# First normalisation split between VectorE and ScalarE, input load in four parts, single-instruction one-hots, and later row copies in the attention blocks

A Trainium2 kernel in raw Bass, reviewed for correctness before it was run.

## The reference

~~~python
import numpy as np
import jax
import jax.numpy as jnp
def _softmax(x, axis=-1):
    return jax.nn.softmax(x, axis=axis)
def _gelu(x):
    return jax.nn.gelu(x, approximate=True)
def _silu(x):
    return jax.nn.silu(x)
def _sigmoid(x):
    return jax.nn.sigmoid(x)
def _layernorm(x, axis=-1, eps=1e-05):
    m = jnp.mean(x, axis=axis, keepdims=True)
    v = jnp.var(x, axis=axis, keepdims=True)
    return (x - m) / jnp.sqrt(v + eps)
def _scatter_add(tgt, idx, src, axis=0):
    return tgt.at[idx].add(src)
def _segment_sum(src, seg, n):
    return jax.ops.segment_sum(src, seg, n)
kernel_name = 'mk_adj_ffn_d2_adj_r2_28273c'
def setup_inputs(seed: int=0):
    np.random.seed(seed)
    _w = jnp.asarray
    def _rec_inputs():
        import jax
        import jax.numpy as jnp
        _gk = jax.random.key(seed)
        x = -0.0002928 + 1 * jax.random.normal(jax.random.fold_in(_gk, 1), (3327, 256), jnp.float32)
        _w = (1.0 + jnp.arange(3327, dtype=jnp.float32)) ** (-0.5)
        _w = _w / _w.mean()
        _pij = jnp.clip(0.00961827 * _w[:, None] * _w[None, :], 0.0, 1.0)
        _a = jax.random.uniform(jax.random.fold_in(_gk, 2), (3327, 3327)) < _pij
        adj = _a.astype(jnp.int32)
        return (x, adj)
    x, adj = _rec_inputs()
    def _L0_gnn_setup():
        import jax, jax.numpy as jnp
        import numpy as np
        N, D_IN, D_OUT = (4096, 256, 256)
        key = jax.random.key(seed)
        ks = jax.random.split(key, 8)
        scale_in = 1.0 / np.sqrt(D_IN)
        scale_cat = 1.0 / np.sqrt(2 * D_OUT)
        return {'x': jax.random.normal(ks[0], (N, D_IN), dtype=jnp.float32), 'adj': jax.random.randint(ks[1], (N, N), 0, 2, dtype=jnp.int32), 'W_self': jax.random.uniform(ks[2], (D_IN, D_OUT), jnp.float32, -scale_in, scale_in), 'b_self': jax.random.uniform(ks[3], (D_OUT,), jnp.float32, -scale_in, scale_in), 'W_nb': jax.random.uniform(ks[4], (D_IN, D_OUT), jnp.float32, -scale_in, scale_in), 'b_nb': jax.random.uniform(ks[5], (D_OUT,), jnp.float32, -scale_in, scale_in), 'W_comb': jax.random.uniform(ks[6], (2 * D_OUT, D_OUT), jnp.float32, -scale_cat, scale_cat), 'b_comb': jax.random.uniform(ks[7], (D_OUT,), jnp.float32, -scale_cat, scale_cat)}
    _L0_gnn_all = _L0_gnn_setup()
    _L0_gnn_in = {k: v for k, v in _L0_gnn_all.items() if k in ('W_self', 'b_self', 'W_nb', 'b_nb', 'W_comb', 'b_comb')}
    del _L0_gnn_all
    def _L0_ffn_setup():
        import jax, jax.numpy as jnp
        import numpy as np
        TOP_K = 6
        CAP_FACTOR = 2.0
        key = jax.random.key(seed)
        ks = jax.random.split(key, 9)
        B, S, D, F, E, SH = (4, 1024, 256, 128, 64, 2)
        return {'x': jax.random.normal(ks[0], (B, S, D), jnp.float32), 'router_w': jax.random.normal(ks[1], (E, D), jnp.float32) * 0.02, 'bias': jnp.zeros((E,), jnp.float32), 'shared_w_gate': jax.random.normal(ks[2], (SH, F, D), jnp.float32) * 0.02, 'shared_w_up': jax.random.normal(ks[3], (SH, F, D), jnp.float32) * 0.02, 'shared_w_down': jax.random.normal(ks[4], (SH, D, F), jnp.float32) * 0.02, 'w_gate': jax.random.normal(ks[5], (E, F, D), jnp.float32) * 0.02, 'w_up': jax.random.normal(ks[6], (E, F, D), jnp.float32) * 0.02, 'w_down': jax.random.normal(ks[7], (E, D, F), jnp.float32) * 0.02}
    _L0_ffn_all = _L0_ffn_setup()
    _L0_ffn_in = {k: v for k, v in _L0_ffn_all.items() if k in ('router_w', 'bias', 'shared_w_gate', 'shared_w_up', 'shared_w_down', 'w_gate', 'w_up', 'w_down')}
    del _L0_ffn_all
    def _L1_gnn_setup():
        import jax, jax.numpy as jnp
        import numpy as np
        N = 4096
        IN_F = 256
        OUT_F = 256
        ALPHA = 0.2
        NEG_INF = -9000000000000000.0
        key = jax.random.key(seed)
        k1, k2, k3, k4, k5 = jax.random.split(key, 5)
        x = jax.random.normal(k1, (N, IN_F), dtype=jnp.float32)
        adj = jax.random.randint(k2, (N, N), 0, 2, dtype=jnp.int32)
        W = jax.random.normal(k3, (OUT_F, IN_F), dtype=jnp.float32) / np.sqrt(IN_F)
        a1 = jax.random.normal(k4, (OUT_F,), dtype=jnp.float32) / np.sqrt(2 * OUT_F)
        a2 = jax.random.normal(k5, (OUT_F,), dtype=jnp.float32) / np.sqrt(2 * OUT_F)
        return {'x': x, 'adj': adj, 'W': W, 'a1': a1, 'a2': a2}
    _L1_gnn_all = _L1_gnn_setup()
    _L1_gnn_in = {k: v for k, v in _L1_gnn_all.items() if k in ('W', 'a1', 'a2')}
    del _L1_gnn_all
    def _L1_ffn_setup():
        import jax, jax.numpy as jnp
        import numpy as np
        B, S, D = (8, 4096, 256)
        E, DFF = (16, 256)
        CAPACITY = 2
        key = jax.random.key(seed)
        ks = jax.random.split(key, 4)
        x = jax.random.normal(ks[0], (B, S, D), dtype=jnp.float32)
        gate_weight = jax.random.normal(ks[1], (D, E), dtype=jnp.float32) * 0.006
        w1 = jax.random.normal(ks[2], (E, D, DFF), dtype=jnp.float32) * 0.02
        b1 = jnp.zeros((E, DFF), dtype=jnp.float32)
        w2 = jax.random.normal(ks[3], (E, DFF, D), dtype=jnp.float32) * 0.02
        b2 = jnp.zeros((E, D), dtype=jnp.float32)
        return {'x': x, 'gate_weight': gate_weight, 'w1': w1, 'b1': b1, 'w2': w2, 'b2': b2}
    _L1_ffn_all = _L1_ffn_setup()
    _L1_ffn_in = {k: v for k, v in _L1_ffn_all.items() if k in ('gate_weight', 'w1', 'b1', 'w2', 'b2')}
    del _L1_ffn_all
    return {'x': x, 'adj': adj, 'L0_gnn_W_self': _L0_gnn_in['W_self'], 'L0_gnn_b_self': _L0_gnn_in['b_self'], 'L0_gnn_W_nb': _L0_gnn_in['W_nb'], 'L0_gnn_b_nb': _L0_gnn_in['b_nb'], 'L0_gnn_W_comb': _L0_gnn_in['W_comb'], 'L0_gnn_b_comb': _L0_gnn_in['b_comb'], 'L0_ffn_router_w': _L0_ffn_in['router_w'], 'L0_ffn_bias': _L0_ffn_in['bias'], 'L0_ffn_shared_w_gate': _L0_ffn_in['shared_w_gate'], 'L0_ffn_shared_w_up': _L0_ffn_in['shared_w_up'], 'L0_ffn_shared_w_down': _L0_ffn_in['shared_w_down'], 'L0_ffn_w_gate': _L0_ffn_in['w_gate'], 'L0_ffn_w_up': _L0_ffn_in['w_up'], 'L0_ffn_w_down': _L0_ffn_in['w_down'], 'L1_gnn_W': _L1_gnn_in['W'], 'L1_gnn_a1': _L1_gnn_in['a1'], 'L1_gnn_a2': _L1_gnn_in['a2'], 'L1_ffn_gate_weight': _L1_ffn_in['gate_weight'], 'L1_ffn_w1': _L1_ffn_in['w1'], 'L1_ffn_b1': _L1_ffn_in['b1'], 'L1_ffn_w2': _L1_ffn_in['w2'], 'L1_ffn_b2': _L1_ffn_in['b2']}
def reference(x, adj, L0_gnn_W_self, L0_gnn_b_self, L0_gnn_W_nb, L0_gnn_b_nb, L0_gnn_W_comb, L0_gnn_b_comb, L0_ffn_router_w, L0_ffn_bias, L0_ffn_shared_w_gate, L0_ffn_shared_w_up, L0_ffn_shared_w_down, L0_ffn_w_gate, L0_ffn_w_up, L0_ffn_w_down, L1_gnn_W, L1_gnn_a1, L1_gnn_a2, L1_ffn_gate_weight, L1_ffn_w1, L1_ffn_b1, L1_ffn_w2, L1_ffn_b2):
    import jax
    import jax.numpy as jnp
    def _L0_gnn_ref(x, adj, W_self, b_self, W_nb, b_nb, W_comb, b_comb):
        import jax, jax.numpy as jnp
        import numpy as np
        N, D_IN, D_OUT = (4096, 256, 256)
        mask = (adj > 0).astype(x.dtype)
        deg = jnp.sum(mask, axis=1, keepdims=True)
        agg = mask @ x / jnp.maximum(deg, 1.0)
        self_f = x @ W_self + b_self
        nb_f = agg @ W_nb + b_nb
        combined = jnp.concatenate([self_f, nb_f], axis=-1)
        out = combined @ W_comb + b_comb
        return jax.nn.relu(out)
    def _L0_ffn_ref(x, router_w, bias, shared_w_gate, shared_w_up, shared_w_down, w_gate, w_up, w_down):
        import jax, jax.numpy as jnp
        import numpy as np
        TOP_K = 6
        CAP_FACTOR = 2.0
        B, S, D = x.shape
        E = router_w.shape[0]
        K = TOP_K
        N = B * S
        C = max(1, int(N * K * CAP_FACTOR / E))
        router_logits = jnp.einsum('bsd,ed->bse', x, router_w) + bias
        hg = jnp.einsum('bsd,efd->bsef', x, shared_w_gate)
        hu = jnp.einsum('bsd,efd->bsef', x, shared_w_up)
        shared_out = jnp.einsum('bsef,edf->bsd', jax.nn.silu(hg) * hu, shared_w_down)
        shared_out = shared_out / shared_w_gate.shape[0]
        router_probs = jax.nn.softmax(router_logits, axis=-1)
        topk_p, topk_i = jax.lax.top_k(router_probs, K)
        topk_p = topk_p / (jnp.sum(topk_p, axis=-1, keepdims=True) + 1e-09)
        x_flat = x.reshape(N, D)
        flat_e = topk_i.reshape(-1)
        flat_g = topk_p.reshape(-1)
        token_ids = jnp.repeat(jnp.arange(N), K)
        order = jnp.argsort(flat_e)
        se = flat_e[order]
        st = token_ids[order]
        sg = flat_g[order]
        M = se.shape[0]
        pos = jnp.arange(M)
        is_first = jnp.concatenate([jnp.ones((1,), bool), se[1:] != se[:-1]])
        group_starts = jax.lax.cummax(pos * is_first.astype(pos.dtype))
        slot = pos - group_starts
        valid = slot < C
        safe_slot = jnp.where(valid, slot, C)
        expert_in = jnp.zeros((E, C + 1, D), x.dtype).at[se, safe_slot].set(x_flat[st])
        expert_gate = jnp.zeros((E, C + 1), x.dtype).at[se, safe_slot].set(sg)
        expert_tok = jnp.full((E, C + 1), N, jnp.int32).at[se, safe_slot].set(st.astype(jnp.int32))
        expert_mask = jnp.zeros((E, C + 1), bool).at[se, safe_slot].set(valid)
        expert_in = expert_in[:, :C]
        expert_gate = expert_gate[:, :C]
        expert_tok = expert_tok[:, :C]
        expert_mask = expert_mask[:, :C]
        hg = jnp.einsum('ecd,efd->ecf', expert_in, w_gate)
        hu = jnp.einsum('ecd,efd->ecf', expert_in, w_up)
        expert_out = jnp.einsum('ecf,edf->ecd', jax.nn.silu(hg) * hu, w_down)
        fm = expert_mask.reshape(-1)
        dst = jnp.where(fm, expert_tok.reshape(-1), N)
        fg = jnp.where(fm, expert_gate.reshape(-1), jnp.zeros((), x.dtype))
        sparse = jax.ops.segment_sum(fg[:, None] * expert_out.reshape(-1, D), dst, num_segments=N + 1)[:N]
        return shared_out + sparse.reshape(B, S, D)
    def _L1_gnn_ref(x, adj, W, a1, a2):
        import jax, jax.numpy as jnp
        import numpy as np
        N = 4096
        IN_F = 256
        OUT_F = 256
        ALPHA = 0.2
        NEG_INF = -9000000000000000.0
        h = x @ W.T
        src = h @ a1
        dst = h @ a2
        e = jax.nn.leaky_relu(src[:, None] + dst[None, :], negative_slope=ALPHA)
        e = jnp.where(adj == 0, jnp.float32(NEG_INF), e)
        attention = jax.nn.softmax(e, axis=1)
        h_prime = attention @ h
        return h_prime
    def _L1_ffn_ref(x, gate_weight, w1, b1, w2, b2):
        import jax, jax.numpy as jnp
        import numpy as np
        B, S, D = (8, 4096, 256)
        E, DFF = (16, 256)
        CAPACITY = 2
        Bx, Sx, Dx = x.shape
        num_experts = gate_weight.shape[1]
        k = Sx // num_experts * CAPACITY
        logits = jnp.einsum('bsd,de->bse', x, gate_weight)
        affinity = jax.nn.softmax(logits, axis=-1).transpose(0, 2, 1)
        gating, index = jax.lax.top_k(affinity, k)
        x_in = jnp.take_along_axis(x[:, None, :, :], index[..., None], axis=2)
        h = jax.nn.gelu(jnp.einsum('bekd,edh->bekh', x_in, w1) + b1[None, :, None, :])
        x_e = jnp.einsum('bekh,ehd->bekd', h, w2) + b2[None, :, None, :]
        weighted = gating[..., None] * x_e
        out = jnp.zeros_like(x)
        idx_flat = index.reshape(Bx, num_experts * k)
        vals_flat = weighted.reshape(Bx, num_experts * k, Dx)
        out = out.at[jnp.arange(Bx)[:, None], idx_flat].add(vals_flat)
        return out
    x = x + _L0_gnn_ref(_layernorm(x, axis=-1), adj, L0_gnn_W_self, L0_gnn_b_self, L0_gnn_W_nb, L0_gnn_b_nb, L0_gnn_W_comb, L0_gnn_b_comb)
    x = x + _L0_ffn_ref(_layernorm(x, axis=-1)[None], L0_ffn_router_w, L0_ffn_bias, L0_ffn_shared_w_gate, L0_ffn_shared_w_up, L0_ffn_shared_w_down, L0_ffn_w_gate, L0_ffn_w_up, L0_ffn_w_down)[0]
    x = x + _L1_gnn_ref(_layernorm(x, axis=-1), adj, L1_gnn_W, L1_gnn_a1, L1_gnn_a2)
    x = x + _L1_ffn_ref(_layernorm(x, axis=-1)[None], L1_ffn_gate_weight, L1_ffn_w1, L1_ffn_b1, L1_ffn_w2, L1_ffn_b2)[0]
    return x
_drawn_inputs = setup_inputs
def setup_inputs(seed=0):
    import zlib
    import numpy as np
    out = dict(_drawn_inputs(seed))
    spreads = {'L0_ffn_bias': (0.0, 0.8), 'L1_ffn_b1': (0.0, 0.8), 'L1_ffn_b2': (0.0, 2.0)}
    factors = {'L0_gnn_b_self': 4.913,
     'L0_gnn_b_nb': 4.255,
     'L0_ffn_router_w': 8.0,
     'L0_ffn_shared_w_gate': 6.714,
     'L0_ffn_shared_w_up': 6.649,
     'L0_ffn_shared_w_down': 6.658,
     'L0_ffn_w_gate': 8.0,
     'L0_ffn_w_up': 8.0,
     'L0_ffn_w_down': 8.0,
     'L1_ffn_gate_weight': 5.337,
     'L1_ffn_w1': 8.0,
     'L1_ffn_w2': 8.0,
     'L1_gnn_a1': 5.147}
    for name, (base, spread) in spreads.items():
        noise = np.random.default_rng([zlib.crc32(name.encode()), seed]).standard_normal(out[name].shape)
        drawn = base * np.exp(spread * noise) if base else spread * noise
        out[name] = jnp.asarray(drawn.astype(out[name].dtype))
    for name, factor in factors.items():
        out[name] = (out[name] * factor).astype(out[name].dtype)
    return out
~~~

## The kernel before

This version passed the check below.

Parts that the change does not touch are left out, as marked.

~~~python
from contextlib import ExitStack
import concourse.bass as bass
from concourse import mybir
P = 128
N = 3327
D = 256
KC = D // P
T = (N + P - 1) // P
NP = T * P
PAD = N - (T - 1) * P
GT = 2
G = T // GT
GW = GT * P
EPS = 1e-5
E0, K0, SH = 64, 6, 2
CAP0 = max(1, int(N * K0 * 2.0 / E0))
B0 = (CAP0 + P - 1) // P
S0 = B0 * P
ZROW = E0 * S0
SKIP = 65536.0
E1 = 16
CAP1 = N // E1 * 2
B1 = (CAP1 + P - 1) // P
S1 = B1 * P
XW = D + E1
TOP_BIT = 29
HT = T // 2
AW = 512
ABLOCKS = [(o, min(AW, NP - o)) for o in range(0, NP, AW)]
ALPHA = 0.2
PEEL = 10
F32, F16, BF16 = mybir.dt.float32, mybir.dt.float16, mybir.dt.bfloat16
I32, U32, U8 = mybir.dt.int32, mybir.dt.uint32, mybir.dt.uint8
ALU, ACT = mybir.AluOpType, mybir.ActivationFunctionType
AX = mybir.AxisListType.X
MAXR = bass.bass_isa.ReduceOp.max
HI, ONE, LO, XSW = 0, D, D + 2, 2 * D + 2
HW = D + 4
class Chain:
    def __init__(self, eng, sem):
        self.eng, self.sem, self.n, self.loop = eng, sem, 0, None
    def inc(self, ins):
        ins.then_inc(self.sem, 1)
        self.n += 1
    def wait(self):
        if self.loop is None:
            self.eng.wait_ge(self.sem, self.n)
        else:
            i, per = self.loop
            self.eng.wait_ge(self.sem, i * per + self.n)
def pipelined(eng, n, parts, chain=None, peel=0):
    late = max(off for _, off in parts)
    early = min(off for _, off in parts)
    def step(s, base=None):
        for fn, off in parts:
# ... lines 56 to 58 left out
            elif 0 <= k < n:
                fn(k, k % 2, k < 2)
    lo, hi = late + 2 + peel, n + early
    pairs = max((hi - lo) // 2, 0)
    before = 0
# ... lines 64 to 89 left out
def cols(k, width):
    return bass.ds(k * width, width)
def bc(ap, shape, axis):
    return ap.unsqueeze(axis).broadcast_to(shape)
def build(nc, d, out, ids, nbuf, ybuf, rbuf):
    top = ExitStack()
    with top:
        def sem(name):
            return top.enter_context(nc.semaphore(name))
        def sems(name, n):
            return [sem(f"{name}{i}") for i in range(n)]
        def stage():
            ctx = ExitStack()
            return ctx, lambda name, shape, dt: ctx.enter_context(nc.sbuf_tensor(name, shape, dt))
        banks = [top.enter_context(nc.psum_tensor(f"bank{i}", [P, 512], F32)) for i in range(8)]
        _ctx, sb = stage()
        top.enter_context(_ctx)
        X = sb("X", [P, T, D], F32)
# ... lines 108 to 124 left out
        VAL = sb("VAL", [P, T, K0], F32)
        DS = sb("DS", [P, T, K0], U32)
        G6 = sb("G6", [P, T, K0], F32)
        DG = sb("DG", [P, T, K0], U32)
        SC = sb("SC", [P, 64], F32)
        m_ctx, sb = stage()
        M = sb("M", [P, T, NP], U8)
        lg_ctx, sb = stage()
        LG = sb("LG", [P, T, E0], F32)
        ctx, sb = stage()
        XS = sb("XS", [P, T, XSW], F16)
# ... lines 136 to 139 left out
        WF = sb("WF", [P, 2 * KC, D], F32)
        BF = sb("BF", [1, D], F32)
# ... lines 142 to 155 left out
        OH = [sb(f"OH{i}", [P, K0, E0], BF16) for i in range(2)]
        OHP = sb("OHP", [P, K0, E0], F32)
# ... lines 158 to 163 left out
        EI = sb("EI", [P, E0, B0], U32)
# ... lines 165 to 177 left out
        H = sb("H", [P, T, HW], F32)
        SD = sb("SD", [P, T, 2], F32)
        dcol = sb("dcol", [P, 3, T], F32)
        HS = sb("HS", [P, D + 2], F32)
# ... lines 182 to 201 left out
        PB = sb("PB", [P, NP], F32)
        QB = sb("QB", [P, NP], F32)
        MM = sb("MM", [P, 6, T], F32)
        dgn = [sb(f"dgn{i}", [P, AW // P, P], F32) for i in range(2)]
        HA = sb("HA", [P, D + 2], F32)
# ... lines 207 to 209 left out
        atp = [sb(f"atp{i}", [P, AW], F32) for i in range(2)]
        num = [sb(f"num{i}", [P, D + 2], F32) for i in range(2)]
        in2.close()
        in1.close()
        ctx.close()
        m_ctx.close()
        ctx, sb = stage()
        XR = sb("XR", [P, T, XW], F32)
        AF = sb("AF", [P, T, E1], F32)
        fxg = [sb(f"fxg{i}", [P, GT * KC, P], F32) for i in range(2)]
        fxT = [sb(f"fxT{i}", [P, KC, GW], F32) for i in range(2)]
        gw = sb("gw", [P, KC, E1], F32)
        SL = sb("SL", [P, T, E1], F32)
        SLI = sb("SLI", [P, T, E1], I32)
        LOW = sb("LOW", [P, T, E1], F32)
        HB = sb("HB", [P, T, E1], F32)
        A16 = sb("A16", [P, T, E1], BF16)
        S16 = sb("S16", [P, T, E1], BF16)
        cmp3 = sb("cmp3", [P, T, 3, E1], BF16)
        thr = sb("thr", [P, E1], I32)
        cand = sb("cand", [P, 3, E1], I32)
        digit = sb("digit", [P, 3, E1], I32)
        bitf = sb("bitf", [P, 3, E1], F32)
        stepf = sb("stepf", [P, 3, E1], F32)
        stepi = sb("stepi", [P, E1], I32)
        oh1 = [sb(f"oh1{i}", [P, E1, P], F16) for i in range(2)]
        inblock = sb("inblock", [P, T, E1, B1], F16)
        R8 = sb("R8", [P, T, E1, B1, 2], F16)
        LI = sb("LI", [P, E1, B1], F32)
        GI = sb("GI", [P, E1, B1], U32)
        SI = sb("SI", [P, E1, B1], U32)
        in1, sb = stage()
        w12 = [sb(f"w12{i}", [P, 2 * KC, D], F32) for i in range(2)]
        b1c = sb("b1c", [P, E1, KC], F32)
        b2b = sb("b2b", [P, E1, D], F32)
        gcol = [sb(f"gcol{i}", [P, B1], F32) for i in range(2)]
        fx = [sb(f"fx{i}", [P, B1, XW], F32) for i in range(2)]
        fT = [sb(f"fT{i}", [P, KC, S1], F32) for i in range(2)]
        fh = [sb(f"fh{i}", [P, KC, S1], F32) for i in range(2)]
        fy = [sb(f"fy{i}", [P, B1, D], F32) for i in range(2)]
        in1.close()
        ctx.close()
        stage_end = sem("stage_end")
        dve_done, act_done, pool_done = sem("dve_done"), sem("act_done"), sem("pool_done")
        x_in, w0_in, adj_in = sems("x_in", 2), sem("w0_in"), sems("adj_in", 2)
        consts = sem("consts")
        var_ready, std_ready = sem("var_ready"), sem("std_ready")
        fold_done, fold_copied = sem("fold_done"), sem("fold_copied")
        xs_ready, mask_ready, agg_done, agg_read = sem("xs_ready"), sem("mask_ready"), sem("agg_done"), sem("agg_read")
        sa_ready, saT_done, saT_copied, comb_done, x1_ready = (
            sem("sa_ready"), sem("saT_done"), sem("saT_copied"), sem("comb_done"), sem("x1_ready"))
        m_kept, vr_ready, sd_ready, xn_ready, xn_out = (
            sem("m_kept"), sem("vr_ready"), sem("sd_ready"), sem("xn_ready"), sems("xn_out", 2))
        x1T_done, x1T_copied, lg_done, lg_copied, oh_made, pos_done, pos_read, rows_ready = (
            sem("x1T_done"), sem("x1T_copied"), sem("lg_done"), sem("lg_copied"), sem("oh_made"), sem("pos_done"),
            sem("pos_read"), sem("rows_ready"))
        zero_ready, zero_out, ids_out, ids_in, zrow_ready = (
            sem("zero_ready"), sem("zero_out"), sem("ids_out"), sem("ids_in"), sem("zrow_ready"))
        exp_in, exp_out = sem("exp_in"), sem("exp_out")
        w1_in, xg_in, xT_done, xT_copied = sem("w1_in"), sems("xg_in", 2), sem("xT_done"), sem("xT_copied")
        hgu_done, sg_ready, acs_ready, sd_done, sd_read = (
            sem("hgu_done"), sem("sg_ready"), sem("acs_ready"), sem("sd_done"), sem("sd_read"))
        exin, exw, exwd = sems("exin", 2), sems("exw", 2), sems("exwd", 2)
        exT_done, exT_copied, exT_mid, exgu_done, exsg_ready, exac_ready, exy_done, exy_copied = (
            sem("exT_done"), sem("exT_copied"), sem("exT_mid"), sem("exgu_done"), sem("exsg_ready"), sem("exac_ready"),
            sem("exy_done"), sem("exy_copied"))
        exy_out = sems("exy_out", 2)
        y6_in, dgc_ready = sems("y6_in", 2), sem("dgc_ready")
        w2_in, va_done, va_copied, sq_sum, bound_done, bound_ready = (
            sem("w2_in"), sem("va_done"), sem("va_copied"), sem("sq_sum"), sem("bound_done"), sem("bound_ready"))
# ... lines 280 to 293 left out
            sem("aff_in"), sem("aff_out"), sem("xr_ready"), sem("xr_out"), sem("x3_out"))
        cmp_ready, cnt_done, sel1_ready, sel1_done = (
            sem("cmp_ready"), sem("cnt_done"), sem("sel1_ready"), sem("sel1_done"))
        oh_ready, oh_used, lt_done = sem("oh_ready"), sem("oh_used"), sem("lt_done")
        fw_in, fv_in, fx_in, g_kept = sems("fw_in", 2), sems("fv_in", 2), sems("fx_in", 2), sem("g_kept")
        fT_done, fT_read, fh_done, fh_ready, fy_done, fy_ready = (
            sem("fT_done"), sem("fT_read"), sem("fh_done"), sem("fh_ready"), sem("fy_done"), sem("fy_ready"))
        y_out = sem("y_out")
        block = top.enter_context(nc.Block())
        def end_stage(eng, k):
            eng.drain().then_inc(stage_end, 1)
            eng.wait_ge(stage_end, 5 * k)
        out_rows = out[0:(T - 1) * P, :].rearrange("(t p) d -> p t d", p=P)
        @block.sync
        def _(sp):
            for h in range(2):
                sp.dma_start(X[:, h * HT:(h + 1) * HT, :], d["x"][:, h * HT:(h + 1) * HT, :]).then_inc(x_in[h], 16)
            for dst, name in ((WselfT, "W_self_T"), (WnbT, "W_nb_T"), (bsn, "b_self_nb"),
                              (bcomb, "b_comb"), (rw, "router_w"), (rb, "router_b")):
                sp.dma_start(dst[tuple(slice(None) for _ in dst.shape)], d[name]).then_inc(w0_in, 16)
            for half in range(2):
                sp.dma_start(Wc[half], d["W_comb"][:, half * KC:(half + 1) * KC, :]).then_inc(w0_in, 16)
            def load_adj(k, par, first):
                for h in range(2):
                    if not (isinstance(k, int) and k < 1):
                        sp.wait_ge(mask_ready, 2 * k - 1 + h)
                    sp.dma_start(adj[h][:, :, :], d["adj"][k, :, h * HT:(h + 1) * HT, :]).then_inc(adj_in[h], 16)
            def store_xn(k, par, first):
                sp.wait_ge(xn_ready, k + 1)
                sp.dma_start(nbuf[cols(k, P), :], xnb[par][:, :, :].rearrange("p a b -> p (a b)")
                             ).then_inc(xn_out[par], 16)
            sp.wait_ge(zero_ready, 1)
            sp.dma_start(ids.rearrange("(p n) o -> p (n o)", p=P), zero[:, :]).then_inc(zero_out, 16)
            pipelined(sp, T, [(load_adj, -2), (store_xn, 2)])
            for s in xn_out:
                sp.wait_ge(s, 16 * T // 2)
# ... lines 330 to 341 left out
            def store_expert(k, par, first):
                sp.wait_ge(exy_copied, 3 * k + 3)
                sp.dma_start(ybuf[bass.ds(k * S0, S0), :].rearrange("(p b) d -> p (b d)", p=P),
                             ex_y[par][:, :, :].rearrange("p b d -> p (b d)")).then_inc(exy_out[par], 16)
            pipelined(sp, E0, [(load_up, -1), (store_expert, 1), (load_down, -1)])
            for s in exy_out:
                sp.wait_ge(s, 16 * E0 // 2)
# ... lines 349 to 385 left out
        def _(pool):
# ... lines 387 to 392 left out
            pool.memset(ones16[:, :], 1.0).then_inc(consts, 1)
            pool.memset(XS[:, :, ONE:LO], 1.0).then_inc(consts, 1)
            pool.iota(iota64[:, :], [[1, E0]], base=0, channel_multiplier=0,
                      allow_small_or_imprecise_dtypes=True).then_inc(consts, 1)
# ... lines 397 to 448 left out
            for t in range(2, T):
                c.wait()
                ins = pool.tensor_tensor(HA[:, :], HA[:, :], H[:, t, 0:D + 2], ALU.add)
                if t < T - 1:
                    c.inc(ins)
            ins.then_inc(ha_ready, 1)
            end_stage(pool, 4)
            end_stage(pool, 5)
# ... lines 457 to 470 left out
                if e:
                    pool.wait_ge(y_out, 16 * B1 * e)
                for b in range(B1):
                    pool.indirect_dma_start(
                        out[:, :], bass.IndirectOffsetOnAxis(ap=SI[:, e, b:b + 1], axis=0), fy[e % 2][:, b, :], None,
                        bounds_check=N - 1, oob_is_err=False, compute_op=ALU.add).then_inc(y_out, 16)
            pool.wait_ge(y_out, 16 * B1 * E1)
            end_stage(pool, 6)
        @block.scalar
        def _(act):
            c = Chain(act, act_done)
            def norm_root(n):
                act.wait_ge(var_ready, n)
                act.activation(stat[:, 1, :], stat[:, 0, :], ACT.Sqrt).then_inc(std_ready, 1)
            norm_root(1)
            act.wait_ge(fold_done, 2)
            act.copy(WF[:, 0:KC, :].rearrange("p c n -> p (c n)"), banks[6][:, :]).then_inc(fold_copied, 1)
            act.copy(WF[:, KC:2 * KC, :].rearrange("p c n -> p (c n)"), banks[7][:, :]).then_inc(fold_copied, 1)
            def copy_saT(k, par, first):
                act.wait_ge(saT_done, k + 1)
                if not first:
                    act.wait_ge(comb_done, k - 1)
                act.copy(saT[par][:, :, :].rearrange("p a b -> p (a b)"), banks[2][:, :]).then_inc(saT_copied, 1)
            def keep_mask(k, par, first):
                act.wait_ge(mask_ready, 2 * k + 2)
                act.copy(M[:, :, cols(k, P)], mt[par][:, :, :]).then_inc(m_kept, 1)
            def root(k, par, first):
                act.wait_ge(vr_ready, k + 1)
                act.activation(sd[par][:, 0:1], mv[par][:, 1:2], ACT.Sqrt).then_inc(sd_ready, 1)
            def copy_x1T(k, par, first):
                act.wait_ge(x1T_done, k + 1)
                if not first:
                    act.wait_ge(lg_done, k - 1)
                act.copy(xTb[par][:, :, :].rearrange("p a b -> p (a b)"), banks[4][:, 0:D]).then_inc(x1T_copied, 1)
            def copy_logits(k, par, first):
                act.wait_ge(lg_done, k + 1)
                if not first:
                    act.wait_ge(oh_made, k - 1)
                act.copy(lgb[par][:, :], banks[5][:, 0:E0]).then_inc(lg_copied, 1)
                act.wait_ge(lg_copied, 2 * k + 1)
                act.copy(LG[:, k, :], lgb[par][:, :]).then_inc(lg_copied, 1)
            pipelined(act, T, [(root, 2), (keep_mask, -1), (copy_saT, 1), (copy_logits, 3), (copy_x1T, 2)])
            end_stage(act, 1)
            act.wait_ge(exp_in, 2)
            act.activation(EXs[:, :, :], EXs[:, :, :], ACT.Exp).then_inc(exp_out, 1)
            act.activation(EX6[:, :, :], EX6[:, :, :], ACT.Exp).then_inc(exp_out, 1)
            def copy_exT(k, par, first, j):
                if j == 0 and not first:
                    act.wait_ge(exgu_done, 2 * k - 2)
                nb = min(2, B0 - 2 * j)
                act.wait_ge(exT_done, 3 * k + j + 1)
                act.copy(ex_T[par][:, :, 2 * j * P:(2 * j + nb) * P],
                         banks[(par + j) % 2][:, 0:KC * nb * P].rearrange("p (c n) -> p c n", c=KC)
                         ).then_inc(exT_copied, 1)
# ... lines 525 to 542 left out
            act.wait_ge(va_done, 1)
            act.copy(W2[:, :, D:D + 2], banks[7][:, 0:2 * KC].rearrange("p (c n) -> p c n", c=KC)).then_inc(va_copied, 1)
            act.wait_ge(bound_done, 1)
            act.activation(SC[:, 1:2], banks[5][:, 0:1], ACT.Sqrt, scale=1.02 * D).then_inc(bound_ready, 1)
            def copy_xT(k, par, first):
                act.wait_ge(xT_done, k + 1)
                if not first:
                    act.wait_ge(hgu_done, 2 * k - 2)
                act.copy(xT[par][:, :, :].rearrange("p a b -> p (a b)"), banks[0][:, 0:D]).then_inc(xT_copied, 1)
            def silu_shared(k, par, first):
                if not first:
# ... lines 554 to 560 left out
            def copy_gxT(k, par, first):
                act.wait_ge(gxT_done, k + 1)
                if not first:
                    act.wait_ge(h_done, k - 1)
                act.copy(gxT[par][:, :, :].rearrange("p a b -> p (a b)"), banks[1][:, 0:D]).then_inc(gxT_copied, 1)
            def copy_h(k, par, first):
                act.wait_ge(h_done, k + 1)
                act.copy(H[:, k, 0:D], banks[6 + par][:, 0:D]).then_inc(h_copied, 1)
                act.copy(SD[:, k, :], banks[6 + par][:, D:D + 2]).then_inc(h_copied, 1)
            pipelined(act, T, [(root_c, 2), (copy_xT, -1), (silu_shared, 0), (copy_gxT, 2), (copy_h, 2)])
            end_stage(act, 3)
            def copy_rows(b):
                o, w = ABLOCKS[b]
                for i in range(2):
                    act.wait_ge(pb_done, 2 * b + i + 1)
                    act.copy((PB, QB)[i][:, o:o + w], banks[4 * (b % 2) + i][:, 0:w]).then_inc(pb_copied, 1)
            copy_rows(0)
            for bi, (o, w) in enumerate(ABLOCKS):
                base = T * bi
                act.wait_ge(pb_copied, 2 * bi + 2)
                def attend_sum(k, par, first):
                    if not first or bi:
                        act.wait_ge(at2_ready, k + base - 1)
                    act.activation(at1[par][:, 0:w], PB[:, o:o + w], ACT.Identity,
                                   bias=dcol[:, 0, k:k + 1] if isinstance(k, int) else dcol[:, 0, bass.ds(k, 1)]
                                   ).then_inc(at1_ready, 1)
                def attend_exp(k, par, first):
                    act.wait_ge(at2_ready, k + base + 1)
                    act.activation(at2[par][:, 0:w], at2[par][:, 0:w], ACT.Exp).then_inc(ate_ready, 1)
                def rows_beside(k, par, first):
                    if isinstance(k, int) and k == PEEL + 2 and bi + 1 < len(ABLOCKS):
                        copy_rows(bi + 1)
                pipelined(act, T, [(attend_sum, 0), (attend_exp, 1), (rows_beside, 0)], peel=PEEL)
            end_stage(act, 4)
            norm_root(2)
            def copy_fxT(k, par, first):
                act.wait_ge(fxT_done, k + 1)
                if not first:
                    act.wait_ge(fl_done, k - 1)
                act.copy(fxT[par][:, :, :].rearrange("p a b -> p (a b)"), banks[par][:, :]).then_inc(fxT_copied, 1)
            def keep_fx(k, par, first):
                act.wait_ge(fxg_ready, k + 1)
                act.copy(XR[:, cols(k, GT), 0:D],
                         fxg[par][:, :, :].rearrange("p (t c) b -> p t (c b)", t=GT)).then_inc(fx_kept, 1)
            pipelined(act, G, [(copy_fxT, 0), (keep_fx, 0)])
            act.wait_ge(aff_in, 1)
            act.activation(AF[:, :, :], AF[:, :, :], ACT.Exp).then_inc(aff_out, 1)
            end_stage(act, 5)
            act.wait_ge(w3_in, 48)
            def gelu(k, par, first):
                if not first:
                    act.wait_ge(fy_done, 2 * k - 2)
                for h in range(KC):
                    act.wait_ge(fh_done, 2 * k + h + 1)
                    act.activation(fh[par][:, h, :], banks[2 + h][:, :], ACT.Gelu_apprx_tanh,
                                   bias=b1c[:, k, h:h + 1]).then_inc(fh_ready, 1)
            pipelined(act, E1, [(gelu, 0)])
            end_stage(act, 6)
        @block.vector
        def _(dve):
            c = Chain(dve, dve_done)
            norms = [0]
            def layer_norm():
                norms[0] += 1
                c.inc(dve.tensor_tensor(stat[:, 0, :], bn[:, :, 1], bn[:, :, 4], ALU.add))
                c.inc(dve.tensor_tensor(stat[:, 1, :], bn[:, :, 1], bn[:, :, 4], ALU.subtract))
                c.inc(dve.tensor_tensor(stat[:, 2, :], bn[:, :, 2], bn[:, :, 5], ALU.add))
                c.wait()
                c.inc(dve.tensor_scalar(mean[:, :], stat[:, 0, :], 0.5, None, ALU.mult))
                c.inc(dve.scalar_tensor_tensor(stat[:, 1, :], stat[:, 1, :], 0.25, stat[:, 1, :], ALU.mult, ALU.mult))
                c.wait()
                c.inc(dve.scalar_tensor_tensor(stat[:, 0, :], stat[:, 2, :], 1.0 / D, stat[:, 1, :], ALU.mult, ALU.add))
                c.wait()
                dve.tensor_scalar(stat[:, 0, :], stat[:, 0, :], EPS, None, ALU.add).then_inc(var_ready, 1)
                dve.wait_ge(std_ready, norms[0])
                c.inc(dve.reciprocal(rstd[:, :], stat[:, 1, :]))
                c.wait()
            def normalise(dst, t):
                return dve.tensor_scalar(dst, X[:, t, :], mean[:, bass.ds(t, 1)], rstd[:, bass.ds(t, 1)],
                                         ALU.subtract, ALU.mult)
            def normalise_group(dst, k):
                for u in range(GT - 1):
                    c.inc(normalise(dst[:, cols(u, KC), :].rearrange("p a b -> p (a b)"), k * GT + u))
                return normalise(dst[:, (GT - 1) * KC:GT * KC, :].rearrange("p a b -> p (a b)"), k * GT + GT - 1)
            def stand_alone():
                dve.memset(SC[0:1, 8:9], 0.0)
            for t in range(T):
                if t % HT == 0:
                    dve.wait_ge(x_in[t // HT], 16)
                c.inc(dve.bn_stats(bn[:, t, :], X[:, t, :]))
            c.wait()
            layer_norm()
            def split(k, par, first):
                c.inc(normalise(xn0[par][:, :], k))
                c.wait()
                c.inc(dve.tensor_copy(XS[:, k, HI:HI + D], xn0[par][:, :]))
                c.wait()
                c.inc(dve.tensor_tensor(XS[:, k, LO:LO + D], xn0[par][:, :], XS[:, k, HI:HI + D], ALU.subtract))
            pipelined(dve, T, [(split, 0)], c)
            c.wait()
            dve.tensor_copy(dg[0][:, :], XS[:, 0, 0:2]).then_inc(xs_ready, 1)
            dve.wait_ge(fold_done, 3)
            dve.wait_ge(w0_in, 128)
            dve.tensor_tensor(BF[:, :], banks[5][0:1, 0:D], bcomb[:, :], ALU.add).then_inc(fold_copied, 1)
            def masks(k, par, first):
                if not first:
                    dve.wait_ge(agg_done, k - 1)
                    dve.wait_ge(m_kept, k - 1)
                for h in range(2):
                    dve.wait_ge(adj_in[h], 16 * k + 16)
                    dve.tensor_scalar(mt[par][:, h * HT:(h + 1) * HT, :], adj[h][:, :, :], 0, None,
                                      ALU.is_gt).then_inc(mask_ready, 1)
            def mean_of_neighbours(k, par, first):
                dve.wait_ge(agg_done, k + 1)
                if not first:
                    dve.wait_ge(saT_done, k - 1)
                c.inc(normalise(sa[par][:, 0:KC, :].rearrange("p a b -> p (a b)"), k))
                c.inc(dve.tensor_scalar(dg[par][:, 0:1], banks[par][:, D:D + 1], 1.0, None, ALU.max))
                c.wait()
# ... lines 680 to 683 left out
            def residual0(k, par, first):
# ... lines 685 to 688 left out
                stand_alone()
                c.inc(dve.bn_stats(bnb[par][:, :], X[:, k, :]))
                c.wait()
                stand_alone()
# ... lines 693 to 695 left out
            def norm1(k, par, first):
# ... lines 697 to 702 left out
                dve.tensor_scalar(xnb[par][:, :, :].rearrange("p a b -> p (a b)"), X[:, k, :], mv[par][:, 0:1],
                                  sd[par][:, 1:2], ALU.subtract, ALU.mult).then_inc(xn_ready, 1)
            def choose(k, par, first):
                dve.wait_ge(lg_copied, 2 * k + 1)
# ... lines 707 to 715 left out
                dve.tensor_tensor(OH[par][:, :, :], iota64[:, :].unsqueeze(1).broadcast_to([P, K0, E0]),
                                  ix8b[par][:, 0:K0].unsqueeze(2).broadcast_to([P, K0, E0]),
                                  ALU.is_equal).then_inc(oh_made, 1)
            def assign(k, par, first):
                dve.wait_ge(pos_done, k + 1)
# ... lines 721 to 736 left out
            dve.tensor_tensor(EXs[:, :, :], LG[:, :, :], MX8[:, :, 0:1].broadcast_to([P, T, E0]),
                              ALU.subtract).then_inc(exp_in, 1)
            dve.tensor_tensor(EX6[:, :, :], MX8[:, :, 0:K0], MX8[:, :, 0:1].broadcast_to([P, T, K0]),
                              ALU.subtract).then_inc(exp_in, 1)
            dve.wait_ge(exp_out, 2)
            c.inc(dve.tensor_reduce(stat[:, 0, :], EXs[:, :, :], AX, ALU.add))
# ... lines 743 to 796 left out
            def norm2(k, par, first):
# ... lines 798 to 802 left out
                dve.tensor_scalar(gx[par][:, :, :].rearrange("p a b -> p (a b)"), X[:, k, :], mvc[par][:, 0:1],
                                  sdc[par][:, 1:2], ALU.subtract, ALU.mult).then_inc(gx_ready, 1)
            def best(k, par, first):
                dve.wait_ge(h_copied, 2 * k + 2)
# ... lines 807 to 814 left out
            for j, (o, w) in enumerate(ABLOCKS):
                dve.wait_ge(accT_done, j + 1)
                ins = dve.tensor_reduce(MM[:, 0, o // P:(o + w) // P],
                                        banks[4 + j % 4][:, 0:w].rearrange("p (a b) -> p a b", b=P), AX, ALU.max)
                ins.then_inc(accT_read, 1)
            dve.wait_ge(accT_read, len(ABLOCKS))
            c.inc(dve.tensor_scalar(MM[:, 1, :], MM[:, 0, :], SC[:, 1:2], -1.0, ALU.subtract, ALU.add))
            c.wait()
# ... lines 823 to 837 left out
            def weigh_sums(b, q):
# ... lines 839 to 845 left out
                if q == ABLOCKS[b][1] // P - 1:
                    ins.then_inc(blk_read, 1)
                    dve.wait_ge(blk_read, b + 1)
                else:
# ... lines 850 to 864 left out
            for bi, (o, w) in enumerate(ABLOCKS):
                base = T * bi
                dve.wait_ge(pb_copied, 2 * bi + 2)
                def attend_max(k, par, first):
                    dve.wait_ge(at1_ready, k + base + 1)
# ... lines 870 to 915 left out
            dve.tensor_tensor(AF[:, :, :], AF[:, :, :], bc(stat[:, 0, :], [P, T, E1], 2),
                              ALU.subtract).then_inc(aff_in, 1)
            dve.wait_ge(aff_out, 1)
            c.inc(dve.tensor_reduce(stat[:, 0, :], AF[:, :, :], AX, ALU.add))
# ... lines 920 to 954 left out
            each(dve, (TOP_BIT + 1) // 2, two_bits, c, 7)
            tb = bc(thr[:, :].bitcast(F32), [P, T, E1], 1)
            c.inc(dve.tensor_tensor(A16[:, :, :], AF[:, :, :], tb, ALU.is_gt))
            c.wait()
            dve.tensor_tensor(S16[:, :, :], AF[:, :, :], tb, ALU.is_equal).then_inc(sel1_ready, 1)
            dve.wait_ge(sel1_done, 1)
            w = T * E1
            c.inc(dve.tensor_copy(SL[:, :, :].rearrange("p t e -> p (t e)"), banks[5][:, 0:w]))
            c.wait()
            c.inc(dve.tensor_tensor(SL[:, :, :], SL[:, :, :], bc(banks[7][:, 0:E1], [P, T, E1], 1), ALU.add))
            c.wait()
            c.inc(dve.scalar_tensor_tensor(SL[:, :, :], SL[:, :, :], float(CAP1), S16[:, :, :], ALU.is_lt, ALU.mult))
            c.wait()
            dve.tensor_tensor(S16[:, :, :], A16[:, :, :], SL[:, :, :], ALU.add).then_inc(sel1_ready, 1)
            dve.wait_ge(sel1_done, 2)
            c.inc(dve.scalar_tensor_tensor(SL[:, :, :].rearrange("p t e -> p (t e)"), banks[6][:, 0:w], 1.0,
                                           S16[:, :, :].rearrange("p t e -> p (t e)"), ALU.add, ALU.mult))
            c.wait()
            c.inc(dve.tensor_scalar(SLI[:, :, :], SL[:, :, :], -1.0, None, ALU.add))
            c.wait()
            c.inc(dve.tensor_scalar(HB[:, :, :].bitcast(I32), SLI[:, :, :], 7, None,
                                    ALU.arith_shift_right))
            c.inc(dve.tensor_scalar(LOW[:, :, :].bitcast(I32), SLI[:, :, :], P - 1, None, ALU.bitwise_and))
            c.wait()
            c.inc(dve.tensor_copy(HB[:, :, :], HB[:, :, :].bitcast(I32)))
            c.inc(dve.tensor_copy(LOW[:, :, :], LOW[:, :, :].bitcast(I32)))
            c.wait()
            c.inc(dve.tensor_tensor(inblock[:, :, :, :].rearrange("p t e b -> p (t e) b"),
                                    bc(HB[:, :, :].rearrange("p t e -> p (t e)"), [P, w, B1], 2),
                                    bc(slots16[:, 0:B1], [P, w, B1], 1), ALU.is_equal))
            c.wait()
            c.inc(dve.tensor_tensor(R8[:, :, :, :, 0].rearrange("p t e b -> p t (e b)"),
                                    inblock[:, :, :, :].rearrange("p t e b -> p t (e b)"),
                                    bc(tokp[:, :, 0], [P, T, E1 * B1], 2), ALU.mult))
            c.inc(dve.tensor_tensor(R8[:, :, :, :, 1].rearrange("p t e b -> p t (e b)"),
                                    inblock[:, :, :, :].rearrange("p t e b -> p t (e b)"),
                                    bc(tokp[:, :, 1], [P, T, E1 * B1], 2), ALU.mult))
            c.wait()
            def one_hot(t, par, first):
                if not first:
                    dve.wait_ge(oh_used, t - 1)
                for e in range(E1):
                    ins = dve.tensor_scalar(oh1[par][:, e, :], slots16[:, 0:P], LOW[:, t, e:e + 1], None, ALU.is_equal)
                ins.then_inc(oh_ready, 1)
            pipelined(dve, T, [(one_hot, 0)])
            dve.wait_ge(lt_done, 1)
            LT = banks[4][:, 0:E1 * B1 * 2].rearrange("p (e b n) -> p e b n", e=E1, b=B1)
            c.inc(dve.tensor_scalar(LI[:, :, :], LT[:, :, :, 0], float(P), None, ALU.mult))
            c.wait()
            c.inc(dve.tensor_tensor(LI[:, :, :], LI[:, :, :], LT[:, :, :, 1], ALU.add))
            c.wait()
            c.inc(dve.tensor_copy(GI[:, :, :], LI[:, :, :]))
            c.inc(dve.tensor_tensor(SI[:, :, :], LI[:, :, :], bc(tail[:, :], [P, E1, B1], 1), ALU.add))
            end_stage(dve, 5)
            def copy_fT(k, par, first):
                if not first:
                    dve.wait_ge(fh_done, 2 * k - 2)
                for j in range(2):
                    dve.wait_ge(fT_done, 2 * k + j + 1)
# ... lines 1014 to 1021 left out
            def weigh(k, par, first):
# ... lines 1023 to 1031 left out
                for b in range(B1):
                    ins = dve.tensor_scalar(fy[par][:, b, :], fy[par][:, b, :], gcol[par][:, b:b + 1], None, ALU.mult)
                    if b < B1 - 1:
                        c.inc(ins)
                ins.then_inc(fy_ready, 1)
            pipelined(dve, E1, [(weigh, 1), (copy_fT, -1), (keep_gates, -1)], c)
            end_stage(dve, 6)
        @block.tensor
        def _(pe):
            pe.wait_ge(consts, 14)
            pe.wait_ge(w0_in, 128)
            for which, (wT, bank) in enumerate(((WselfT, banks[6]), (WnbT, banks[7]))):
                for dc in range(KC):
# ... lines 1045 to 1231 left out
            for bi, (o, w) in enumerate(ABLOCKS):
                pe.wait_ge(pb_copied, 2 * bi + 2)
                if bi == 1:
                    pe.wait_ge(hs_read, 1)
                def attend(k, par, first):
                    pe.wait_ge(atp_ready, k + T * bi + 1)
                    for q in range(w // P):
                        mm = pe.matmul(banks[4 * (bi % 2) + q][:, 0:D + 1], atp[par][:, cols(q, P)], H[:, k, 0:D + 1],
                                       start=(isinstance(k, int) and k == 0), stop=(isinstance(k, int) and k == T - 1),
                                       skip_group_check=True)
                    mm.then_inc(atp_used, 1)
                def rows_beside(k, par, first):
                    if isinstance(k, int) and k == PEEL + 1:
                        if bi + 1 < len(ABLOCKS):
                            if bi:
                                pe.wait_ge(blk_read, bi)
                            rows(bi + 1)
                        if bi == 0:
# ... lines 1250 to 1252 left out
                pipelined(pe, T, [(attend, 0), (rows_beside, 0)], peel=PEEL)
                pe.wait_ge(atp_used, T * (bi + 1))
                pe.drain().then_inc(blk_done, 1)
            end_stage(pe, 4)
# ... lines 1257 to 1269 left out
            with pe.Fori(0, (TOP_BIT + 1) // 2) as i:
                for t in range(T):
                    if t % HT == 0:
                        pe.wait_ge(cmp_ready, i * 2 + (t // HT + 1))
                    mm = pe.matmul(banks[4][:, 0:3 * E1], ones16[:, :], cmp3[:, t, :, :].rearrange("p j e -> p (j e)"),
                                   start=(t == 0), stop=(t == T - 1))
# ... lines 1276 to 1291 left out
            def place(t, par, first):
                pe.wait_ge(oh_ready, t + 1)
                for e in range(E1):
                    mm = pe.matmul(banks[4][:, cols(e, 2 * B1)], oh1[par][:, e, :],
# ... lines 1296 to 1337 left out
def kernel(**inputs):
# ... lines 1339 to 1376 left out
    for name, a in arrays.items():
        a = np.ascontiguousarray(a)
        feeds[f"in_{name}"] = a
        aps[name] = nc.dram_tensor(f"in_{name}", a.shape, mybir.dt.from_np(a.dtype), kind="ExternalInput").ap()
    out = nc.dram_tensor("out", (N, D), F32, kind="ExternalOutput").ap()
    ids = nc.dram_tensor("ids", (E0 * S0, 1), U32, kind="Internal").ap()
    nbuf = nc.dram_tensor("nbuf", (NP, D), F32, kind="Internal").ap()
    ybuf = nc.dram_tensor("ybuf", (E0 * S0 + 1, D), F32, kind="Internal").ap()
    rbuf = nc.dram_tensor("rbuf", (NP, XW), F32, kind="Internal").ap()
# ... lines 1386 to 1388 left out
~~~

## The change

The change shortens serial stretches of the kernel. The input arrives in four DMAs so that statistics start earlier. ScalarE rounds the normalised rows to fp16 high halves while VectorE normalises the next row and subtracts for the low halves. The sixteen per-expert compares of the second FFN's one-hot become one broadcast `tensor_tensor` on an fp16 copy of the slot's low bits, and ScalarE copies the next attention block's rows two trips later, so that it is less likely to wait on TensorE.

~~~diff
--- before.py
+++ after.py
@@ -23,8 +23,9 @@
 B1 = (CAP1 + P - 1) // P
 S1 = B1 * P
 XW = D + E1
 TOP_BIT = 29
+XPARTS = [(T * i // 4, T * (i + 1) // 4) for i in range(4)]
 HT = T // 2
 AW = 512
 ABLOCKS = [(o, min(AW, NP - o)) for o in range(0, NP, AW)]
 ALPHA = 0.2
@@ -221,8 +222,9 @@
         gw = sb("gw", [P, KC, E1], F32)
         SL = sb("SL", [P, T, E1], F32)
         SLI = sb("SLI", [P, T, E1], I32)
         LOW = sb("LOW", [P, T, E1], F32)
+        LO16 = sb("LO16", [P, T, E1], F16)
         HB = sb("HB", [P, T, E1], F32)
         A16 = sb("A16", [P, T, E1], BF16)
         S16 = sb("S16", [P, T, E1], BF16)
         cmp3 = sb("cmp3", [P, T, 3, E1], BF16)
@@ -250,10 +252,11 @@
         in1.close()
         ctx.close()
         stage_end = sem("stage_end")
         dve_done, act_done, pool_done = sem("dve_done"), sem("act_done"), sem("pool_done")
-        x_in, w0_in, adj_in = sems("x_in", 2), sem("w0_in"), sems("adj_in", 2)
+        x_in, w0_in, adj_in = sems("x_in", len(XPARTS)), sem("w0_in"), sems("adj_in", 2)
         consts = sem("consts")
+        xn0_ready, hi_copied, lo_ready = sem("xn0_ready"), sem("hi_copied"), sem("lo_ready")
         var_ready, std_ready = sem("var_ready"), sem("std_ready")
         fold_done, fold_copied = sem("fold_done"), sem("fold_copied")
         xs_ready, mask_ready, agg_done, agg_read = sem("xs_ready"), sem("mask_ready"), sem("agg_done"), sem("agg_read")
         sa_ready, saT_done, saT_copied, comb_done, x1_ready = (
@@ -305,10 +308,10 @@
             eng.wait_ge(stage_end, 5 * k)
         out_rows = out[0:(T - 1) * P, :].rearrange("(t p) d -> p t d", p=P)
         @block.sync
         def _(sp):
-            for h in range(2):
-                sp.dma_start(X[:, h * HT:(h + 1) * HT, :], d["x"][:, h * HT:(h + 1) * HT, :]).then_inc(x_in[h], 16)
+            for (a, z), s in zip(XPARTS, x_in):
+                sp.dma_start(X[:, a:z, :], d["x"][:, a:z, :]).then_inc(s, 16)
             for dst, name in ((WselfT, "W_self_T"), (WnbT, "W_nb_T"), (bsn, "b_self_nb"),
                               (bcomb, "b_comb"), (rw, "router_w"), (rb, "router_b")):
                 sp.dma_start(dst[tuple(slice(None) for _ in dst.shape)], d[name]).then_inc(w0_in, 16)
             for half in range(2):
@@ -482,8 +485,12 @@
             def norm_root(n):
                 act.wait_ge(var_ready, n)
                 act.activation(stat[:, 1, :], stat[:, 0, :], ACT.Sqrt).then_inc(std_ready, 1)
             norm_root(1)
+            def high_halves(k, par, first):
+                act.wait_ge(xn0_ready, k + 1)
+                act.copy(XS[:, k, HI:HI + D], xn0[par][:, :]).then_inc(hi_copied, 1)
+            pipelined(act, T, [(high_halves, 0)])
             act.wait_ge(fold_done, 2)
             act.copy(WF[:, 0:KC, :].rearrange("p c n -> p (c n)"), banks[6][:, :]).then_inc(fold_copied, 1)
             act.copy(WF[:, KC:2 * KC, :].rearrange("p c n -> p (c n)"), banks[7][:, :]).then_inc(fold_copied, 1)
             def copy_saT(k, par, first):
@@ -587,11 +594,11 @@
                 def attend_exp(k, par, first):
                     act.wait_ge(at2_ready, k + base + 1)
                     act.activation(at2[par][:, 0:w], at2[par][:, 0:w], ACT.Exp).then_inc(ate_ready, 1)
                 def rows_beside(k, par, first):
-                    if isinstance(k, int) and k == PEEL + 2 and bi + 1 < len(ABLOCKS):
+                    if isinstance(k, int) and k == PEEL + 4 and bi + 1 < len(ABLOCKS):
                         copy_rows(bi + 1)
-                pipelined(act, T, [(attend_sum, 0), (attend_exp, 1), (rows_beside, 0)], peel=PEEL)
+                pipelined(act, T, [(attend_sum, 0), (attend_exp, 1), (rows_beside, 0)], peel=PEEL + 2)
             end_stage(act, 4)
             norm_root(2)
             def copy_fxT(k, par, first):
                 act.wait_ge(fxT_done, k + 1)
@@ -643,21 +650,25 @@
                     c.inc(normalise(dst[:, cols(u, KC), :].rearrange("p a b -> p (a b)"), k * GT + u))
                 return normalise(dst[:, (GT - 1) * KC:GT * KC, :].rearrange("p a b -> p (a b)"), k * GT + GT - 1)
             def stand_alone():
                 dve.memset(SC[0:1, 8:9], 0.0)
-            for t in range(T):
-                if t % HT == 0:
-                    dve.wait_ge(x_in[t // HT], 16)
-                c.inc(dve.bn_stats(bn[:, t, :], X[:, t, :]))
+            for (a, z), s in zip(XPARTS, x_in):
+                dve.wait_ge(s, 16)
+                for t in range(a, z):
+                    c.inc(dve.bn_stats(bn[:, t, :], X[:, t, :]))
             c.wait()
             layer_norm()
-            def split(k, par, first):
-                c.inc(normalise(xn0[par][:, :], k))
-                c.wait()
-                c.inc(dve.tensor_copy(XS[:, k, HI:HI + D], xn0[par][:, :]))
-                c.wait()
-                c.inc(dve.tensor_tensor(XS[:, k, LO:LO + D], xn0[par][:, :], XS[:, k, HI:HI + D], ALU.subtract))
-            pipelined(dve, T, [(split, 0)], c)
+            def rows0(k, par, first):
+                if not first:
+                    dve.wait_ge(hi_copied, k - 1)
+                    dve.wait_ge(lo_ready, k - 1)
+                normalise(xn0[par][:, :], k).then_inc(xn0_ready, 1)
+            def low_halves(k, par, first):
+                dve.wait_ge(hi_copied, k + 1)
+                dve.tensor_tensor(XS[:, k, LO:LO + D], xn0[par][:, :], XS[:, k, HI:HI + D],
+                                  ALU.subtract).then_inc(lo_ready, 1)
+            pipelined(dve, T, [(rows0, 0), (low_halves, 1)])
+            dve.wait_ge(lo_ready, T)
             c.wait()
             dve.tensor_copy(dg[0][:, :], XS[:, 0, 0:2]).then_inc(xs_ready, 1)
             dve.wait_ge(fold_done, 3)
             dve.wait_ge(w0_in, 128)
@@ -976,9 +987,9 @@
                                     ALU.arith_shift_right))
             c.inc(dve.tensor_scalar(LOW[:, :, :].bitcast(I32), SLI[:, :, :], P - 1, None, ALU.bitwise_and))
             c.wait()
             c.inc(dve.tensor_copy(HB[:, :, :], HB[:, :, :].bitcast(I32)))
-            c.inc(dve.tensor_copy(LOW[:, :, :], LOW[:, :, :].bitcast(I32)))
+            c.inc(dve.tensor_copy(LO16[:, :, :], LOW[:, :, :].bitcast(I32)))
             c.wait()
             c.inc(dve.tensor_tensor(inblock[:, :, :, :].rearrange("p t e b -> p (t e) b"),
                                     bc(HB[:, :, :].rearrange("p t e -> p (t e)"), [P, w, B1], 2),
                                     bc(slots16[:, 0:B1], [P, w, B1], 1), ALU.is_equal))
@@ -992,11 +1003,10 @@
             c.wait()
             def one_hot(t, par, first):
                 if not first:
                     dve.wait_ge(oh_used, t - 1)
-                for e in range(E1):
-                    ins = dve.tensor_scalar(oh1[par][:, e, :], slots16[:, 0:P], LOW[:, t, e:e + 1], None, ALU.is_equal)
-                ins.then_inc(oh_ready, 1)
+                dve.tensor_tensor(oh1[par][:, :, :], bc(slots16[:, 0:P], [P, E1, P], 1),
+                                  bc(LO16[:, t, :], [P, E1, P], 2), ALU.is_equal).then_inc(oh_ready, 1)
             pipelined(dve, T, [(one_hot, 0)])
             dve.wait_ge(lt_done, 1)
             LT = banks[4][:, 0:E1 * B1 * 2].rearrange("p (e b n) -> p e b n", e=E1, b=B1)
             c.inc(dve.tensor_scalar(LI[:, :, :], LT[:, :, :, 0], float(P), None, ALU.mult))
~~~

## The check

The check is the build for the chip, then a run in the instruction-level simulator with its race detector on. The run must end, and the outputs must be finite and agree with the reference within bounds. The ways it can end:

A. it passes
B. a data race: two accesses to the same memory (SBUF, PSUM or DRAM) that nothing orders, a PSUM bank conflict among them
C. a semaphore race: a wait that different increments can meet, or an increment or clear that is not ordered with a wait and can change what the wait sees
D. deadlock or hang: instructions wait on each other for ever, whether the build finds the cycle, the simulator stops, or the run times out
E. NaN or inf turns up in an output or on the way
F. wrong values: finite, but they differ from the reference by more than the check allows
G. a read of memory that was never written or still holds another tile's data, or an access out of bounds
H. the build refuses the kernel: no space, an operand or instruction that the hardware rules do not allow, or a check of the builder such as low-precision accumulation
I. the chip stops the program with an error

## The review, before the run

**Constants.** T = 26, HT = 13, and there are 7 attention blocks. `XPARTS` is (0,6), (6,13), (13,19), (19,26), which covers every tile once.

**Input load.** Each part has its own semaphore, and DVE waits for 16 on each before that part's `bn_stats`. All four waits precede `layer_norm()`, so `normalise` may read any tile of X.

**xn0 and XS hand-off (the largest change).**
- `rows0(k)` writes `xn0[par]` and raises `xn0_ready`. ACT waits `xn0_ready >= k + 1`, copies to the HI columns and raises `hi_copied`.
- `low_halves(k)` waits `hi_copied >= k + 1`. That covers its read of HI. It also covers its read of xn0, because ACT's increment follows its wait on the DVE write. The Trainium skill's "VectorE: DVE Perf Modes" page says program order alone does not make a same-engine read-after-write safe; here a semaphore path exists.
- Reuse: `rows0(k)` overwrites the buffer of k-2. It waits `hi_copied >= k - 1` (ACT's read of k-2) and `lo_ready >= k - 1` (DVE's own read of k-2). `low_halves(k-2)` runs at step k-1, before `rows0(k)` at step k, so the wait can be met.
- Start and end: `rows0(0)` and `rows0(1)` do not wait. `low_halves(0)` needs only ACT's copy of row 0. The DVE loop peels steps 0..2, loops over 3..24 and finishes with 25 and 26. Each of the three semaphores ends at 26.
- Each new semaphore of the hand-off is raised only by compute instructions of one engine, so no wait can be met by the wrong increment.
- `dve.wait_ge(lo_ready, T)` precedes the `xs_ready` increment. The last `low_halves` has already waited for `hi_copied >= 26`, so TensorE's reads follow both halves. HI (0..255), ONE (256..257) and LO (258..513) are disjoint.
- The chain `c` is no longer used inside this loop, so dropping it from `pipelined` is consistent.

**Deadlock through the fold.** ACT now copies banks 6 and 7 after 26 high-half copies. Those copies depend only on DVE, and DVE waits on `fold_done` only after the split. The visible fold start on TensorE needs `consts` and `w0_in`. No cycle is visible. The `fold_copied` total is still two from ACT and one from DVE.

**Attention rows.** With `peel=PEEL + 2`, the first looped step is 1 + 2 + 12 = 15, so k = 14 is still a Python integer and `copy_rows(bi + 1)` is emitted once per block. Before, the limit was 13 and k was 12; the parity is unchanged.
- TensorE issues `rows(bi + 1)` at its k = 11. ACT has then issued sums through 14 and exps through 13, more than before, so the wait on `pb_done` is easier to meet.
- Blocks alternate bank halves, and the next block on ACT, DVE and PE waits `pb_copied >= 2 * bi + 2`. The later copy still precedes TensorE's reuse of the banks.

**One-hot.**
- `LO16` is written under `c.inc` and followed by `c.wait()`. Values 0..127 are exact in fp16.
- An unselected token has SLI = -1, low bits 127 and block -1, so its R8 entries are zero as before.
- Both operands broadcast to [P, 16, 128], as in `OH`. Indexing by a register before the broadcast is the same dynamic row offset that `XS[:, k, ...]` uses.
- `oh_ready` still rises once per t, and the `oh_used` guard is unchanged. No visible line reads `LOW` as float afterwards.

**Space and numerics.** `LO16` takes 832 bytes per partition in a stage of roughly 127 KiB. Five semaphores are added; about 150 in all is an estimate, below the 256 on the core, of which some are reserved. LO is computed from the HI actually stored, so a difference in ACT's fp16 rounding would largely cancel.

**Least trusted place.** The `rows0`/`low_halves`/`high_halves` exchange deserves the least trust; its counts close on every trip.

A 93%, B 2%, C 1%, D 1%, E 0.5%, F 1%, G 0.5%, H 1%, I 0%.

Forecast: A

## The result

The version passed the check.

## Which parts matter

Each of these was run through the same check:

- the change without its part at lines 309 to 310 (from `for h in range(2):`) of the kernel before: deadlocked ("DeadlockException: Deadlock detected! / simulate(): machine quiescent with 20 timeline(s) still parked — deadlock: /   core 0 I-2936: parked on SemWait { wait: SyncWait { sync_type: semaphore, id: 115, ant_name: Some("var_ready"), wait_mode: sem_ge_imm, wait_value: Some(1), wait_reg: None }, receive_overhead_ns: 8 }")
- the change without its part at lines 647 to 659 (from `for t in range(T):`) of the kernel before: failed with a data race ("RaceCondition: Single-core race (core 0) / READ(X) without proper synchronization with prior op WRITE(X) that updates x_in1 to 16, but this READ only waited on x_in1 >= 0. The prior op is SDMA packets on HWDGE queue of SP (qSPDynamicHW) engines 0,1,2,3,4,5,6,7,8,9,10,11,12,13,14,15 (#1 on engine 0). / Prior Instruction I-53 :  SP DMACopy out=[dt.float32@X_set+1536:[[6656, 128], [1, 1792]]] in=[dt.float32@in_x_set+1536:[[6656, 128], [1, 1792]]] queue=qSPDynamicHW mode=Copy oob_is_err=True cce_op=AluOpType.bypass single_packet=False ant_dge_precooked=True ")

## Why

The whole version ran to its end with the race detector on, so the orderings below held in that run. The two runs with a part left out both concern the input load. The other places rest on the full pass and on counting.

**Input load.** SP now raises four semaphores, `.then_inc(s, 16)` for each range in `XPARTS`. DVE waits `dve.wait_ge(s, 16)` before the `bn_stats` of exactly that range: tiles 0–5, 6–12, 13–18 and 19–25. The two sides have to change together, and the runs show both halves of that.

- Old loads with new waits deadlocked. In code order DVE stands at the third `dve.wait_ge(s, 16)`, on `x_in[2]`. The `var_ready` increment in `layer_norm()` lies behind that wait. ACT stands at `act.wait_ge(var_ready, n)` in `norm_root(1)`. SP, which alone raises `x_in`, has only two loads and never raises `x_in[2]`. So DVE waits for an increment nobody issues, and ACT waits for DVE. The tool names ACT's end of this: `var_ready` with wait value 1. DVE's end is read from the code.
- New loads with the old DVE part raced. The old loop waits on `x_in[1]` only at t = 13, but the second DMA now carries tiles 6–12. The message agrees: its destination starts at 1536 = 6 × 256 and covers 1792 = 7 × 256 elements, and the READ "only waited on x_in1 >= 0". That run also kept the old `split`, which never raises `xn0_ready`. ACT's `high_halves` would then have waited for an increment nobody issues, but the race was reported and no run shows that hang.

**xn0 and XS.** ACT reads `xn0[par]` only after `act.wait_ge(xn0_ready, k + 1)`. `low_halves(k)` waits `hi_copied >= k + 1`, which covers its read of both HI and `xn0`. `rows0(k)` waits `hi_copied >= k - 1` and `lo_ready >= k - 1` before it overwrites row k-2. `low_halves(k-2)` is issued one step earlier, so the wait can be met. Waiting `hi_copied >= k` in `low_halves` would leave the read of HI unordered with ACT's write of it; not run. `dve.wait_ge(lo_ready, T)` keeps `xs_ready` behind the last low half.

**Peel.** In ACT's attention loop the latest offset is 1, so the first looped step is 1 + 2 + 12 = 15. Step 14 still has a Python integer k, and `k == PEEL + 4` fires once per block. With the old `peel=PEEL` the loop would start at 13, k = 14 would be a register, and `copy_rows(bi + 1)` would never be emitted. The next block's `pb_copied >= 2 * bi + 2` would then never be met; not run.

**One-hot.** The values 0..127 in `LO16` are exact in fp16, so `is_equal` against `slots16` gives the same marks. `oh_ready` still rises once per t, and `oh_used` still guards the pair of buffers. A leftover read of `LOW` as float would have seen integer bits; no printed line does that.

The evidence does not settle how much time any part saves. It also does not test the hand-off, the peel or the one-hot with each left out.

## On a chip

The simulator pass does not show whether the chip's ScalarE rounds fp32 to fp16 as the simulator does; the code limits the effect by subtracting the stored high half, but nothing shown measures it. Any gain in speed is also open, since no timing is shown.

## The review in hindsight

The forecast was right. The step that decided it was the trip-by-trip count of the new hand-off: `rows0(k)` against `hi_copied >= k - 1` and `lo_ready >= k - 1`, with the peeled, looped and final steps listed and each semaphore ending at 26. The peel count was equally useful, because it tied `k == PEEL + 4` to a first looped step of 15.

The input load received only a few sentences, yet they held the point that matters: "Each part has its own semaphore, and DVE waits for 16 on each before that part's `bn_stats`." The runs with a part left out show that this agreement between SP and DVE is necessary on both sides.

One soft spot is the fold, which was closed with "No cycle is visible" because much of TensorE's code is not printed. The review marked the limit, and the pass agrees with it.

## What to carry to other kernels

When a load is cut into more pieces, check producer and consumer range by range: every semaphore waited on must be raised, and every tile must be read behind a wait that covers the piece that now carries it. The runs show a hang with the old loads under the new waits and a race with the new loads under the old waits. Keep one semaphore per piece in flight where each piece is waited for on its own: the Trainium skill's "DMA: Bandwidth & Descriptors" page says that two DMAs in flight on one semaphore can satisfy a wait before the first has fully landed.
